# A change to a kernel

A Trainium2 kernel in Tile. Each change is traced through the code before it is run; then its result is given, and at the end why.

## The inputs

The reference program's inputs, by name, type and shape:

~~~text
x: float32 [2708, 128]
adj: float32 [2708, 2708]
L0_gnn_msg_w: float32 [128, 256]
L0_gnn_msg_b: float32 [128]
L0_gnn_upd_w: float32 [128, 256]
L0_gnn_upd_b: float32 [128]
L0_gnn_ln_w: float32 [128]
L0_gnn_ln_b: float32 [128]
L1_gnn_W_msg: float32 [128, 128]
L1_gnn_b_msg: float32 [128]
L1_gnn_W_q: float32 [128, 128]
L1_gnn_W_k: float32 [128, 128]
L1_gnn_gate_bias: float32 []
L1_gnn_W_upd: float32 [256, 128]
L1_gnn_b_upd: float32 [128]
L1_gnn_ln_gamma: float32 [128]
L1_gnn_ln_beta: float32 [128]
L2_gnn_W: float32 [128, 128]
L2_gnn_b: float32 [128]
L2_gnn_att_wl: float32 [128]
L2_gnn_att_wr: float32 [128]
L2_gnn_att_b: float32 [1]
L3_gnn_W: float32 [128, 128]
L3_gnn_b: float32 [128]
~~~

## The kernel

This version passes the check below. Parts that the changes do not touch are left out, as marked.

~~~python
import math
from contextlib import ExitStack
import numpy as np
import concourse.bass as bass
import concourse.tile as tile
from concourse import mybir
from concourse.masks import make_identity
from concourse._compat import with_exitstack
F32 = mybir.dt.float32
BF16 = mybir.dt.bfloat16
U32 = mybir.dt.uint32
AF = mybir.ActivationFunctionType
ALU = mybir.AluOpType
AX = mybir.AxisListType
PSUM = bass.MemoryType.PSUM
P = 128
BANK = 512
# ... lines 18 to 24 left out
def spans(start, stop, step):
    return [(a, min(a + step, stop)) for a in range(start, stop, step)]
@with_exitstack
def gnn_stack(ctx: ExitStack, tc: tile.TileContext, t, out: bass.AP):
    nc = tc.nc
    N, D = t["x"].shape
    assert D == P
    NT = -(-N // P)
    NFULL = N // P
    rows = [min(P, N - i * P) for i in range(NT)]
    adj, adjT = t["adj"], t["adjT"]
    const = ctx.enter_context(tc.tile_pool(name="const", bufs=1))
    keep = ctx.enter_context(tc.tile_pool(name="keep", bufs=1))
    ident = const.tile([P, P], F32, name="ident")
    make_identity(nc, ident)
# ... lines 40 to 56 left out
    if NFULL < NT:
        nc.sync.dma_start(out=x[:rows[-1], NT - 1, :], in_=t["x"][NFULL * P:, :])
    def wide(v, n=D):
        return v[:, :, None].to_broadcast([v.shape[0], v.shape[1], n])
    def over_tiles(r, n=NT, p=P):
        return r[:p, None, :].to_broadcast([p, n, r.shape[1]])
    def groups():
        g = [(a, b, P) for a, b in spans(0, NFULL, BANK // D)]
        if NFULL < NT:
            g.append((NFULL, NT, rows[-1]))
        return g
    class Values:
# ... lines 69 to 78 left out
        def mul(self, a, b):
            return self.tt(a, b, ALU.mult)
# ... lines 81 to 94 left out
        def sqrt(self, a):
            s = self.act(a, AF.Sqrt)
            q = self.mul(a, self.recip(s))
            return self.ts(self.add(s, q), 0.5, ALU.mult)
        def norm(self, sq):
            return self.sqrt(self.ts(sq, TINY * TINY, ALU.max))
        def shrink(self, n):
            return self.ts(self.recip(self.ts(n, TINY, ALU.max)), MAXNORM, ALU.mult, 1.0, ALU.min)
        def artanh_over(self, z):
            zc = self.ts(z, ZMAX, ALU.min)
            q = self.recip(self.ts(zc, -1.0, ALU.mult, 1.0, ALU.add))
            q = self.mul(self.ts(zc, 1.0, ALU.add), q)
            a = self.ts(self.act(q, AF.Ln), 0.5, ALU.mult)
            f = self.mul(a, self.recip(z))
            s = self.mul(z, z)
            p = self.ts(s, 1.0 / 9.0, ALU.mult, 1.0 / 7.0, ALU.add)
# ... lines 111 to 119 left out
    def scaled(dst, src, v):
        nc.vector.tensor_tensor(dst, src, wide(v), op=ALU.mult)
# ... lines 122 to 126 left out
    def normalize(dst, src, st, a, b, V):
        even, odd = st[:, a:b, 1], st[:, a:b, 4]
        d = V.tt(even, odd, ALU.subtract)
        q = V.new(d)
        nc.vector.scalar_tensor_tensor(q, d, 0.25, d, op0=ALU.mult, op1=ALU.mult)
        m = V.tt(st[:, a:b, 2], st[:, a:b, 5], ALU.add)
        nc.vector.scalar_tensor_tensor(q, m, 1.0 / D, q, op0=ALU.mult, op1=ALU.add)
        r = V.recip(V.sqrt(V.ts(q, LN_EPS, ALU.add)))
        mu = V.ts(V.tt(even, odd, ALU.add), 0.5, ALU.mult)
        off = V.new(d)
        nc.vector.scalar_tensor_tensor(off, mu, -1.0, r, op0=ALU.mult, op1=ALU.mult)
        for i in range(a, b):
            c = slice(i - a, i - a + 1)
            if i % 3 == 2:
                nc.scalar.activation(dst[:, i, :], src[:, i, :], AF.Identity, bias=off[:, c], scale=r[:, c])
            else:
                nc.vector.tensor_scalar(dst[:, i, :], src[:, i, :], r[:, c], off[:, c], op0=ALU.mult, op1=ALU.add)
    def resnorm(h, xb, g, st, V):
        st2 = V.pool.tile([P, NT, 6], F32, name=f"{V.tag}_st2")
        for a, b in runs():
            normalize(h, h, st, a, b, V)
            nc.vector.tensor_tensor(h[:, a:b, :], h[:, a:b, :], over_tiles(g, b - a), op=ALU.mult)
# ... lines 149 to 152 left out
    def transposed(dst, src, psum):
        for n, (a, b, r) in enumerate(groups()):
            ps = psum.tile([P, BANK], F32, name="ps")
            for i in range(a, b):
                nc.tensor.transpose(ps[:, (i - a) * P:(i - a) * P + r], src[:r, i, :], ident[:r, :r])
            w = (b - a - 1) * P + r
            (nc.scalar.copy if n % 2 else nc.vector.tensor_copy)(dst[:, a * P:a * P + w], ps[:, :w])
    def linear_T(dst, w, src, psum, bias=None):
        for a, b in spans(0, N, BANK):
            ps = psum.tile([P, BANK], F32, name="ps")
# ... lines 163 to 167 left out
    def sums(dst, a, b, r, terms, psum, bias):
        ps = psum.tile([P, BANK // D, D], F32, name="ps")
        for i in range(a, b):
            for k, (src, w) in enumerate(terms):
                nc.tensor.matmul(ps[:r, i - a, :], src[:, i * P:i * P + r], w,
                                 start=k == 0, stop=k == len(terms) - 1)
        nc.vector.tensor_tensor(dst, ps[:r, :b - a, :], over_tiles(bias, b - a, r), op=ALU.add)
    def linear_rows(dst, terms, psum, bias=None):
        nc.vector.memset(dst[:, NT - 1, :], 0.0)
        for a, b, r in groups():
            ps = psum.tile([P, BANK // D, D], F32, name="ps")
            for i in range(a, b):
                for k, (src, w) in enumerate(terms):
# ... lines 181 to 184 left out
            else:
                nc.vector.tensor_tensor(dst[:r, a:b, :], ps[:r, :b - a, :], over_tiles(bias, b - a, r), op=ALU.add)
    NB = 22
    JB = -(-N // NB)
    NFB = N // JB
    CAP, RG = 5, 25
    NC = P // RG
    LR = NC * RG
    LT = -(-N // LR)
    OV = 16
    EDGE = float(P)
    FP16 = mybir.dt.float16
    D_SCALE, A_SCALE = 2.0 ** 8, 2.0 ** 10
    HALF = P // 2
    HB = 8
    PB = BANK // P
    thirds = spans(0, NB, HB)
    def even(n):
        m = n // 16 * 16
        return [(0, m), (m, n)] if 0 < m < n else [(0, n)]
    with ExitStack() as l0:
        wp = l0.enter_context(tc.tile_pool(name="l0", bufs=1))
        aggT = wp.tile([P, LT * LR], F32, name="aggT")
        msg_s, msg_d = weight("L0_msg_wT", 0), weight("L0_msg_wT", P)
        upd_x, upd_a = weight("L0_upd_wT", 0), weight("L0_upd_wT", P)
        msg_b, msg_br = column("L0_gnn_msg_b"), across("L0_gnn_msg_b")
        upd_b, ln_w, ln_b = across("L0_gnn_upd_b"), across("L0_gnn_ln_w"), across("L0_gnn_ln_b")
        bad_n = wp.tile([1, 1], mybir.dt.int32, name="bad_n")
        with ExitStack() as msg:
            mp = msg.enter_context(tc.tile_pool(name="msg", bufs=1))
            dram = msg.enter_context(tc.tile_pool(name="tables", bufs=1, space=bass.MemoryType.DRAM))
            d_tab = dram.tile([NB * JB, D], F32, name="d_tab")
            s_tab = dram.tile([NT * P, D], F32, name="s_tab")
            sq_tab = dram.tile([2, NT * P, D], FP16, name="sq_tab")
            tri = mp.tile([JB, P], BF16, name="tri")
            one = mp.tile([P, RG], F32, name="one")
            nc.vector.tensor_add(one, ident[:, 0:RG], ident[:, RG:2 * RG])
            for k in range(2, CAP):
                nc.vector.tensor_add(one, one, ident[:, k * RG:(k + 1) * RG])
            same = mp.tile([P, P], FP16, name="same")
            nc.vector.memset(same, 0.0)
            nc.vector.tensor_copy(same[:2 * RG, :CAP * RG].rearrange("p (k i) -> p k i", k=CAP),
                                  one[:2 * RG, None, :].to_broadcast([2 * RG, CAP, RG]))
            nc.vector.tensor_copy(same[HALF:HALF + 2 * RG, :], same[:2 * RG, :])
            own = mp.tile([P, RG], F32, name="own")
            nc.vector.tensor_scalar(own, one, 1.0 / A_SCALE, None, op0=ALU.mult)
            spread = mp.tile([P, NC, 32], F32, name="spread")
            nc.vector.memset(spread, 0.0)
            fold = mp.tile([HALF, 32], F32, name="fold")
            nc.vector.tensor_add(fold, ident[:HALF, :32], ident[:HALF, 32:HALF])
            nc.vector.tensor_copy(spread[:, :, :RG], ident[:, :LR].rearrange("p (c i) -> p c i", c=NC))
            DA = D + RG
            dA = [mp.tile([JB, NB, NC, DA], FP16, name=f"dA{q}") for q in range(2)]
# ... lines 238 to 246 stand in the diff
                    out=trif[:, :JB], in_=trif[:, :JB], compare_op=ALU.is_gt, fill=0.0, base=0,
                    pattern=[[1, JB]], channel_multiplier=-1)
# ... lines 249 to 284 stand in the diff
                nc.gpsimd.memset(v[:, :, :, LR:], 0.0)
            for v in W_all:
                nc.gpsimd.memset(v, 0.0)
            lp = msg.enter_context(tc.tile_pool(name="load", bufs=3))
            ap_ = msg.enter_context(tc.tile_pool(name="rowsof", bufs=3))
            mk = msg.enter_context(tc.tile_pool(name="masks", bufs=2))
            sp = msg.enter_context(tc.tile_pool(name="ranks", bufs=3))
            op_ = msg.enter_context(tc.tile_pool(name="past", bufs=1))
            gp = msg.enter_context(tc.tile_pool(name="fetch", bufs=3))
            vp = msg.enter_context(tc.tile_pool(name="values", bufs=3))
            up = msg.enter_context(tc.tile_pool(name="sums", bufs=2))
            ep = msg.enter_context(tc.tile_pool(name="slots", bufs=5))
            p_misc = msg.enter_context(tc.tile_pool(name="ps_misc", bufs=1, space=PSUM))
            p_slot = msg.enter_context(tc.tile_pool(name="ps_slot", bufs=1, space=PSUM))
            p_out = msg.enter_context(tc.tile_pool(name="ps_out", bufs=1, space=PSUM))
            sl_all = [p_slot.tile([P, 2, BANK], F32, name=f"sl{n}") for n in range(3)]
            for v in sl_all:
# ... lines 302 to 307 stand in the diff
                    self.r = min(P, N - self.r0)
                    self.at, self.mask, self.rk, self.S = ([None for _ in thirds] for _ in range(4))
                    self.ps, self.ar, self.far, self.ix = {}, {}, {}, {}
                def when(self):
                    base = (self.t - 1) * NB
                    yield base + 8, self.load_s
                    for h, (b0, b1) in enumerate(thirds):
                        b = base + b0
                        yield b - 10, lambda h=h: self.load(h)
                        yield b - 1, lambda h=h: self.find(h)
                        at = (1, 3, 5, 7) if b1 - b0 == HB else (1, 2, 4, 5)
                        for n in range(2):
                            m = 2 * h + n
                            yield b + at[n], lambda h=h, n=n: self.rank(h, n)
                            yield b - 5 + 4 * n, lambda m=m: self.load_row(m)
                            yield b + at[2 + n], lambda m=m: self.rank_row(m)
                            yield b + at[2 + n], lambda m=m: self.past(m)
                            yield b + at[2 + n], lambda m=m: self.largest_of(m)
                        yield b + 9, lambda h=h: self.part0(h)
                        yield b + 10, lambda h=h: self.part1(h)
                        for k, wait in enumerate(((12, 13, 14, 15, 16), (8, 8, 9, 11, 11), (14, 15, 16, 17, 18))[h]):
# ... lines 329 to 334 stand in the diff
                        yield b + 2 + n * 9, lambda n=n: self.fetch(n)
# ... lines 336 to 345 stand in the diff
                        src = sq_tab[q, self.r0:self.r0 + LR, :].rearrange("(c i) d -> i c d", c=NC)
                        for k, (a, e) in enumerate(spans(0, NC, 3)):
                            p = k * HALF + q * RG
                            nc.sync.dma_start(out=self.s3[p:p + RG, :e - a, :], in_=src[:, a:e, :])
                def load(self, h):
                    r0, r = self.r0, self.r
                    a = self.at[h] = lp.tile([JB, HB, P], F32, name="at")
                    b0, b1 = thirds[h]
                    full = min(b1, NFB)
                    if r < P:
                        nc.vector.memset(a, 0.0)
                    elif full < b1:
                        nc.vector.memset(a[:, full - b0, :], 0.0)
                    src = adjT[b0 * JB:full * JB, r0:r0 + r].rearrange("(b p) i -> p b i", p=JB)
                    for p0, p1 in even(JB):
                        nc.sync.dma_start(out=a[p0:p1, :full - b0, :r], in_=src[p0:p1])
                    if full < b1:
                        for p0, p1 in even(N - NFB * JB):
                            nc.sync.dma_start(out=a[p0:p1, full - b0, :r],
                                              in_=adjT[NFB * JB + p0:NFB * JB + p1, r0:r0 + r])
                def find(self, h):
                    n = thirds[h][1] - thirds[h][0]
                    self.mask[h] = mk.tile([JB, HB, P], BF16, name="mask")
                    nc.vector.tensor_scalar(self.mask[h][:, :n, :], self.at[h][:, :n, :], 0.0, None,
                                            op0=ALU.not_equal)
                def rank(self, h, n):
                    if n == 0:
                        self.rk[h] = sp.tile([JB, HB, P], BF16, name="rk")
                    b = slice(n * PB, min((n + 1) * PB, thirds[h][1] - thirds[h][0]))
                    ps = p_misc.tile([P, PB, P], F32, name="ps")[:, :b.stop - b.start, :]
                    nc.tensor.matmul(ps, tri, self.mask[h][:, b, :], start=True, stop=True)
                    nc.scalar.copy(self.rk[h][:, b, :], ps[:JB])
                def group_adj(self, h):
                    n = thirds[h][1] - thirds[h][0]
                    return self.at[h][:, :n, :LR].rearrange("p b (c i) -> p b c i", c=NC)
                def part0(self, h):
                    nc.scalar.activation(dA[0][:, thirds[h][0]:thirds[h][1], :, D:], self.group_adj(h), AF.Copy,
                                         scale=A_SCALE)
                def part1(self, h):
                    b = slice(*thirds[h])
                    nc.vector.scalar_tensor_tensor(dA[1][:, b, :, D:], self.group_adj(h), A_SCALE,
                                                   dA[0][:, b, :, D:], op0=ALU.mult, op1=ALU.subtract)
                def slot(self, h, k):
# ... lines 389 to 391 left out
                    nc.vector.tensor_scalar(
                        self.S[h][:, :n, :, k * RG:(k + 1) * RG],
                        self.rk[h][:, :n, :LR].rearrange("p b (c i) -> p b c i", c=NC), EDGE + k, None,
                        op0=ALU.is_equal)
                def load_row(self, m):
                    b1 = min((m + 1) * PB, NB)
                    n_in = min(b1 * JB, N) - m * PB * JB
                    ar = self.ar[m] = ap_.tile([P, PB, JB], F32, name="ar")
                    if self.r < P:
                        nc.vector.memset(ar, 0.0)
                    elif n_in < (b1 - m * PB) * JB:
                        nc.vector.memset(ar.rearrange("p b j -> p (b j)")[:, n_in:(b1 - m * PB) * JB], 0.0)
                    nc.sync.dma_start(out=ar.rearrange("p b j -> p (b j)")[:self.r, :n_in],
                                      in_=adj[self.r0:self.r0 + self.r, m * PB * JB:m * PB * JB + n_in])
                def rank_row(self, m):
                    ps = self.ps[m] = p_misc.tile([P, PB, P], F32, name="ps")
                    for b in range(m * PB, min((m + 1) * PB, NB)):
                        nc.tensor.matmul(ps[:, b % PB, :JB + 1], self.mask[b // HB][:, b % HB, :], tri[:, :JB + 1],
                                         start=True, stop=True)
                def past(self, m):
                    if m == 0:
                        self.o = op_.tile([P, NB, JB], F32, name="o")
                        self.cand = vp.tile([P, NB // 2, 8], F32, name="cand")
                        self.count = vp.tile([P, NB], F32, name="count")
                    b = slice(m * PB, min((m + 1) * PB, NB))
                    n = b.stop - b.start
                    nc.vector.scalar_tensor_tensor(self.o[:, b, :], self.ps[m][:, :n, :JB], EDGE + CAP,
                                                   self.ar[m][:, :n, :], op0=ALU.is_ge, op1=ALU.mult)
                    nc.vector.tensor_scalar(self.count[:, b], self.ps[m][:, :n, JB], -float(CAP), 0.0,
                                            op0=ALU.add, op1=ALU.max)
                def largest_of(self, m):
                    for b in range(m * PB, min((m + 1) * PB, NB), 2):
                        nc.vector.max(self.cand[:, b // 2, :], self.o[:, b:b + 2, :].rearrange("p b j -> p (b j)"))
                def largest(self):
                    c = self.cand.rearrange("p g e -> p (g e)")
                    self.v = vp.tile([P, OV], F32, name="v")
                    for e in range(0, OV, 8):
                        nc.vector.max(self.v[:, e:e + 8], c)
                        if e + 8 < OV:
                            nc.vector.match_replace(c, self.v[:, e:e + 8], c, 0.0)
                def check(self):
                    some = vp.tile([P, OV], F32, name="some")
                    twin = vp.tile([P, OV], F32, name="twin")
                    n = vp.tile([P, 3], F32, name="n")
                    nc.vector.tensor_scalar(some, self.v, 0.0, None, op0=ALU.is_gt)
                    nc.vector.tensor_tensor(twin[:, 1:], self.v[:, 1:], self.v[:, :OV - 1], op=ALU.is_equal)
                    nc.vector.tensor_tensor(twin[:, 1:], twin[:, 1:], some[:, 1:], op=ALU.mult)
# ... lines 439 to 441 left out
                    nc.vector.tensor_tensor(n[:, 2:3], n[:, 2:3], n[:, 0:1], op=ALU.subtract)
                    nc.vector.tensor_tensor(bad[:, self.t:self.t + 1], n[:, 2:3], n[:, 1:2], op=ALU.add)
                def start_far(self, n):
                    g = self.far[n] = gp.tile([P, 8, D], F32, name="far")
                    nc.sync.dma_start(
                        out=g, in_=s_tab[self.r0:self.r0 + P, :][:, None, :].to_broadcast([P, 8, D]))
                def where(self, n):
                    ix = self.ix[n] = gp.tile([P, 8], U32, name="ix")
                    nc.vector.max_index(ix, self.v[:, n * 8:n * 8 + 8], self.o.rearrange("p b j -> p (b j)"))
                def fetch(self, n):
                    for k in range(8):
                        nc.gpsimd.indirect_dma_start(
                            out=self.far[n][:, k, :], out_offset=None, in_=d_tab[:, :],
                            in_offset=bass.IndirectOffsetOnAxis(ap=self.ix[n][:, k:k + 1], axis=0),
                            compute_op=ALU.add)
                def far_gelu(self, n):
                    nc.scalar.activation(self.far[n], self.far[n], AF.Gelu)
                def far_sum(self, k):
                    w, f = self.v[:, k:k + 1], self.far[k // 8][:, k % 8, :]
                    if k == 0:
                        self.extra = up.tile([P, D], F32, name="extra")
                        nc.vector.tensor_scalar(self.extra, f, w, None, op0=ALU.mult)
                    else:
                        nc.vector.scalar_tensor_tensor(self.extra, f, w, self.extra, op0=ALU.mult, op1=ALU.add)
                def turn(self):
                    ps = self.ps_t = p_misc.tile([P, PB, P], F32, name="ps")[:, :2, :].rearrange("p a b -> p (a b)")
                    a = self.agg
                    nc.tensor.matmul(ps[:, :32 * NC], self.extra, spread.rearrange("p c i -> p (c i)"),
                                     start=True, stop=False)
                    nc.tensor.matmul(ps[:, :P], a[:, 0, :], ident, start=False, stop=False)
                    nc.tensor.matmul(ps[:, P:32 * NC], a[:HALF, 1, :], fold, start=False, stop=True)
                def close(self):
                    nc.scalar.copy(aggT[:, self.r0:self.r0 + LR].rearrange("p (c i) -> p c i", c=NC),
                                   self.ps_t[:, :32 * NC].rearrange("p (c i) -> p c i", c=NC)[:, :, :RG])
                def pick(self, b, sl):
                    h, n = divmod(b, HB)
                    group = [sl[:, c // 3, c % 3 * DA:(c % 3 + 1) * DA] for c in range(NC)]
                    for c in range(NC):
                        for q in range(2):
                            nc.tensor.matmul(group[c], self.S[h][:, n, c, :], dA[q][:, b, c, :],
                                             start=c % 3 == 0 and q == 0, stop=False)
                    for k, (a, e) in enumerate(spans(0, NC, 3)):
                        p = slice(k * HALF, k * HALF + 2 * RG)
                        out = sl[:, k, :(e - a) * DA].rearrange("p (c e) -> p c e", c=e - a)[:, :, :D]
                        nc.tensor.matmul(out, same[p], self.s3[p, :e - a, :], start=False, stop=True)
                def add_up(self, pair):
                    if pair[0][0] == 0:
                        self.acc = p_out.tile([P, 2, D], F32, name="acc")
                    jobs = [(b, g, W, c, c * 32, 0) for b, g, _, W in pair for c in range(4)]
                    jobs += [(b, g, W, 4, b % 2 * 32, 1) for b, g, _, W in pair]
                    for b, g, W, c, q, k in jobs:
                        ends = b == NB - 1 and q >= HALF or b >= NB - 2 and k == 1
                        nc.tensor.matmul(self.acc[q:q + 32, k, :], W[:, c, :], g[:, c, :],
                                         start=b == 0 and k == 0, stop=ends)
                    if pair[-1][0] == NB - 1:
                        self.agg = up.tile([P, 2, D], F32, name="agg")
                        for k, m in ((0, P), (1, HALF)):
                            nc.scalar.activation(self.agg[:m, k, :], self.acc[:m, k, :], AF.Copy,
                                                 accum_out=tot[:m, self.t, k:k + 1])
# ... lines 501 to 507 stand in the diff
                    nc.vector.tensor_tensor(
                        W[:, :, :RG].rearrange("p (k c) i -> p k c i", k=2), columns_of(sl, D, DA),
                        own[:, None, None, :].to_broadcast([P, 2, 3, RG]), op=ALU.mult)
                late = []
                for block in range(LT * NB):
                    i, b = divmod(block, NB)
                    while steps and steps[0][0] < block:
                        steps.pop(0)[2]()
                    sl, W = sl_all[block % len(sl_all)], W_all[block % len(W_all)]
                    R[i].pick(b, sl)
                    g = ep.tile([P, 6, D], F32, name="g")
                    nc.scalar.activation(g.rearrange("p (k c) d -> p k c d", k=2), columns_of(sl, 0, D), AF.Gelu,
                                         scale=1.0 / D_SCALE)
                    if late:
                        weigh(*late[-1])
                    while steps and steps[0][0] == block:
                        steps.pop(0)[2]()
                    late.append((b, g, sl, W))
                    if len(late) == LAG + 2:
                        R[(block - LAG) // NB].add_up(late[:2])
                        late = late[2:]
                weigh(*late[-1])
                R[-1].add_up(late)
                for _, _, step in steps:
                    step()
            most = vp.tile([P, 1], F32, name="most")
            ones = vp.tile([P, 1], F32, name="ones")
            fine = vp.tile([P, LT], F32, name="fine")
            nc.vector.memset(ones, 1.0)
            nc.vector.tensor_tensor(fine, tot[:, :, 0], tot[:, :, 1], op=ALU.add)
            nc.vector.tensor_tensor(fine, fine, fine, op=ALU.is_equal)
            nc.vector.tensor_tensor(bad, bad, fine, op=ALU.subtract)
            nc.vector.tensor_scalar(bad, bad, 1.0, None, op0=ALU.add)
            nc.vector.tensor_reduce(most, bad, AX.X, ALU.add)
            ps = p_misc.tile([P, BANK // P, P], F32, name="ps")
# ... lines 543 to 545 left out
        with tc.If(n_bad > 0), ExitStack() as msg:
            mp = msg.enter_context(tc.tile_pool(name="all", bufs=1))
            ap_ = msg.enter_context(tc.tile_pool(name="adjrows", bufs=2))
            gp = msg.enter_context(tc.tile_pool(name="gelu", bufs=3))
            psum = msg.enter_context(tc.tile_pool(name="ps_l0", bufs=2, space=PSUM))
            pbc = msg.enter_context(tc.tile_pool(name="ps_bc", bufs=2, space=PSUM))
            sel = mp.tile([3 * RG, RG], BF16, name="sel")
            nc.vector.tensor_add(sel, ident[:3 * RG, 0:RG], ident[:3 * RG, RG:2 * RG])
            nc.vector.tensor_add(sel, sel, ident[:3 * RG, 2 * RG:3 * RG])
            xT = mp.tile([P, N], F32, name="xT")
            sT = mp.tile([P, N], F32, name="sT")
            dT = mp.tile([P, N], F32, name="dT")
            transposed(xT, x, psum)
            linear_T(sT, msg_s, xT, psum, bias=msg_b)
            linear_T(dT, msg_d, xT, psum)
            HALF_N = -(-N // 2)
            halves = spans(0, N, HALF_N)
            part = mp.tile([P, N, len(halves)], F32, name="part")
            for g0 in range(0, N, RG):
# ... lines 565 to 570 left out
                for n in (2 * RG, RG):
                    nc.gpsimd.tensor_tensor(a[:n, :], a[:n, :], s[:n, :], op=ALU.subtract)
                    nc.gpsimd.tensor_copy(s[:n, :], a[:n, :])
                for i in range(g0, min(g0 + RG, N)):
                    one = sel[:, i - r0:i - r0 + 1].to_broadcast([3 * RG, P])
                    g = gp.tile([P, N], F32, name="g")
                    nc.scalar.activation(g, dT, AF.Gelu, bias=sT[:, i:i + 1])
                    for h, (b0, b1) in enumerate(halves):
                        bc = pbc.tile([P, HALF_N], F32, name="bc")
                        for c0, c1 in spans(b0, b1, BANK):
                            nc.tensor.matmul(bc[:, c0 - b0:c1 - b0], one, s[:, c0:c1], start=True, stop=True)
                        nc.vector.scalar_tensor_tensor(
                            g[:, b0:b1], g[:, b0:b1], 1.0, bc[:, :b1 - b0], op0=ALU.mult, op1=ALU.mult,
                            accum_out=part[:, i, h:h + 1])
            nc.vector.tensor_add(aggT[:, :N], part[:, :, 0], part[:, :, 1])
        xT = l0.enter_context(tc.tile_pool(name="l0x", bufs=1)).tile([P, N], F32, name="xT")
        with tc.tile_pool(name="ps_xT", bufs=4, space=PSUM) as psum:
            transposed(xT, x, psum)
        with ExitStack() as upd:
            rp = upd.enter_context(tc.tile_pool(name="upd", bufs=1))
            psum = upd.enter_context(tc.tile_pool(name="ps_upd", bufs=4, space=PSUM))
# ... lines 592 to 595 left out
            nc.gpsimd.tensor_tensor(xb, x, over_tiles(ln_b), op=ALU.add)
            nc.vector.memset(h[:, NT - 1, :], 0.0)
            for a, b, r in groups():
                g = h[:r, a:b, :]
                sums(g, a, b, r, [(xT, upd_x), (aggT, upd_a)], psum, upd_b)
# ... lines 601 to 604 left out
    with ExitStack() as l1:
        wp = l1.enter_context(tc.tile_pool(name="l1", bufs=1))
        stream = l1.enter_context(tc.tile_pool(name="adj1", bufs=3))
        xT = wp.tile([P, N], F32, name="xT")
        qT = wp.tile([P, N], F32, name="qT")
        mT = wp.tile([P, N], F32, name="mT")
        aggT = wp.tile([P, N], F32, name="aggT")
# ... lines 612 to 615 left out
        msg_bc, msg_br = column("L1_gnn_b_msg"), across("L1_gnn_b_msg")
        gate_b = across("L1_gnn_gate_bias")
        upd_b, gamma, beta = across("L1_gnn_b_upd"), across("L1_gnn_ln_gamma"), across("L1_gnn_ln_beta")
        with ExitStack() as pre:
            psum = pre.enter_context(tc.tile_pool(name="ps_pre1", bufs=2, space=PSUM))
            wT = []
            for w in (w_q, w_k):
                ps = psum.tile([P, BANK], F32, name="ps")
                nc.tensor.transpose(ps[:, :P], w, ident)
                wT.append(wp.tile([P, P], F32, name=f"wT{len(wT)}"))
                nc.vector.tensor_copy(wT[-1], ps[:, :P])
            w_qk = wp.tile([P, P], F32, name="w_qk")
            ps = psum.tile([P, BANK], F32, name="ps")
            nc.tensor.matmul(ps[:, :P], wT[0], wT[1], start=True, stop=True)
            nc.vector.tensor_copy(w_qk, ps[:, :P])
            for a, b, r in groups():
                c = slice(a * P, (b - 1) * P + r)
                n = c.stop - c.start
                ps = psum.tile([P, BANK], F32, name="ps")
                for i in range(a, b):
                    nc.tensor.transpose(ps[:, (i - a) * P:(i - a) * P + r], x[:r, i, :], ident[:r, :r])
                nc.scalar.copy(xT[:, c], ps[:, :n])
                ps = psum.tile([P, BANK], F32, name="ps_m")
                nc.tensor.matmul(ps[:, :n], w_msg, xT[:, c], start=True, stop=True)
                nc.scalar.activation(mT[:, c], ps[:, :n], AF.Identity, bias=msg_bc)
                ps = psum.tile([P, BANK], F32, name="ps_q")
                nc.tensor.matmul(ps[:, :n], w_qk, mT[:, c], start=True, stop=True)
                nc.vector.tensor_copy(qT[:, c], ps[:, :n])
                sums(mrow[:r, a:b, :], a, b, r, [(xT, w_msg)], psum, msg_br)
            nc.gpsimd.tensor_tensor(xb, x, over_tiles(beta), op=ALU.add)
        with ExitStack() as att:
            gp = att.enter_context(tc.tile_pool(name="gates", bufs=2))
            pacc = att.enter_context(tc.tile_pool(name="ps_agg1", bufs=1, space=PSUM))
            plog = att.enter_context(tc.tile_pool(name="ps_log", bufs=2, space=PSUM))
            acc = pacc.tile([P, N], F32, name="acc")
            for j, r in enumerate(rows):
                at = stream.tile([P, N], F32, name="at")
                nc.sync.dma_start(out=at[:r, :], in_=adjT[j * P:j * P + r, :])
                w = gp.tile([P, N], F32, name="w")
                for a, b in spans(0, N, BANK):
                    lg = plog.tile([P, BANK], F32, name="lg")
                    nc.tensor.matmul(lg[:r, :b - a], mT[:, j * P:j * P + r], qT[:, a:b], start=True, stop=True)
                    nc.scalar.activation(w[:r, a:b], lg[:r, :b - a], AF.Sigmoid, bias=gate_b[:r, :],
                                         scale=1.0 / math.sqrt(D))
                nc.vector.tensor_mul(w[:r, :], w[:r, :], at[:r, :])
                nc.vector.tensor_mul(w[:r, :], w[:r, :], at[:r, :])
                for a, b in spans(0, N, BANK):
                    nc.tensor.matmul(acc[:, a:b], mrow[:r, j, :], w[:r, a:b], start=j == 0, stop=j == NT - 1)
            for a, b in spans(0, N, BANK):
                nc.vector.tensor_copy(aggT[:, a:b], acc[:, a:b])
        with ExitStack() as upd:
            rp = upd.enter_context(tc.tile_pool(name="upd1", bufs=1))
            psum = upd.enter_context(tc.tile_pool(name="ps_upd1", bufs=4, space=PSUM))
# ... lines 669 to 672 left out
            for a, b, r in groups():
                g = h[:r, a:b, :]
                sums(g, a, b, r, [(xT, upd_x), (aggT, upd_a)], psum, upd_b)
# ... lines 676 to 679 left out
    with ExitStack() as l2:
        wp = small
        dram = ctx.enter_context(tc.tile_pool(name="l2d", bufs=1, space=bass.MemoryType.DRAM))
# ... lines 683 to 692 left out
        def mobius_add(dst, a, y, sumv, aa, yy, tmp, V):
# ... lines 694 to 696 left out
            ba = V.ts(aa, -1.0, ALU.mult, 1.0, ALU.add)
            by = V.ts(yy, -1.0, ALU.mult, 1.0, ALU.add)
# ... lines 699 to 703 left out
        pairs = l2.enter_context(ExitStack())
# ... lines 705 to 712 left out
        nc.vector.tensor_scalar(off, ident, -1.0, 1.0, op0=ALU.mult, op1=ALU.add)
        with ExitStack() as pre:
            pp = pre.enter_context(tc.tile_pool(name="pre2", bufs=1))
            psum = pre.enter_context(tc.tile_pool(name="ps_pre2", bufs=4, space=PSUM))
            W = Values(pp, "w2_")
            xT = pp.tile([P, N], F32, name="xT")
            h = pp.tile([P, NT, D], F32, name="h")
            u = pp.tile([P, NT, D], F32, name="u")
            tmp = pp.tile([P, NT, D], F32, name="tmp")
            sv = pp.tile([P, NT, D], F32, name="sv")
            yb = pp.tile([P, NT, D], F32, name="yb")
# ... lines 724 to 726 left out
            transposed(xT, x, psum)
# ... lines 728 to 730 left out
            linear_rows(u, [(xT, w_T)], psum)
# ... lines 732 to 738 left out
            bsq = pp.tile([P, D], F32, name="bsq")
# ... lines 740 to 745 left out
            by = pp.tile([P, D], F32, name="by")
            nc.vector.tensor_scalar(by, bias, bk, None, op0=ALU.mult)
            nc.vector.tensor_copy(yb, over_tiles(by))
# ... lines 749 to 752 left out
            nc.vector.tensor_scalar(bv, x2, -1.0, 1.0, op0=ALU.mult, op1=ALU.add)
            rb = W.recip(bv)
            nc.vector.tensor_tensor(X0, W.ts(x2, 1.0, ALU.add), rb, op=ALU.mult)
            scaled(X, h, W.ts(rb, 2.0, ALU.mult))
            f = W.artanh_over(W.norm(x2))
            score = []
            for w in (att_l, att_r):
                nc.vector.tensor_tensor(tmp, h, over_tiles(w), op=ALU.mult)
                score.append(W.mul(f, W.rowsum(tmp)))
            sl = W.ts(score[0], att_b, ALU.add)
            nc.vector.tensor_copy(sr, score[1])
            prod = [pp.tile([P, NT, KP], F32, name=f"prod{k}") for k in range(2)]
            part = pp.tile([P, NT], BF16, name="part")
# ... lines 766 to 768 left out
            for q in range(3):
                nc.vector.tensor_copy(part, rest)
                for n in range(3):
                    nc.vector.tensor_copy(prod[0][:, :, 3 * q + n], part)
                    nc.vector.tensor_scalar(prod[1][:, :, 3 * n + q], part, -1.0, None, op0=ALU.mult)
                rest = W.tt(rest, part, ALU.subtract)
            transposed(XT, X, psum)
            jobs = [(slB, P, lambda i, r: sl[:r, i:i + 1].to_broadcast([r, P]))]
            jobs += [(aux[k], KP, lambda i, r, k=k: prod[k][:r, i, :]) for k in range(2)]
            for dst, m, src in jobs:
                for n, (a, b, r) in enumerate(groups()):
                    ps = psum.tile([P, BANK], F32, name="ps")
                    for i in range(a, b):
                        nc.tensor.transpose(ps[:m, (i - a) * P:(i - a) * P + r], src(i, r), ident[:r, :r])
                    w = (b - a - 1) * P + r
                    (nc.scalar.copy if n % 2 else nc.vector.tensor_copy)(dst[:, a * P:a * P + w], ps[:m, :w])
# ... lines 785 to 787 left out
        assert all(b - a <= 3 * BANK for a, b in halves)
        G = 3
        V0T = wp.tile([P, 2, BANK], F32, name="V0T")
        nc.vector.memset(V0T, 0.0)
        with ExitStack() as att:
# ... lines 793 to 797 left out
            pacc = att.enter_context(tc.tile_pool(name="ps_acc2", bufs=1, space=PSUM))
            pg = att.enter_context(tc.tile_pool(name="ps_g", bufs=4, space=PSUM))
            class Pair:
                acc = {}
                def __init__(self, hf, j):
                    self.hf, self.j, self.r = hf, j, rows[j]
# ... lines 804 to 814 left out
                def gram(self, on_vector):
                    self.m = self.new(pm, "m")
                    for a, b in spans(0, self.w, BANK):
                        ps = pg.tile([P, BANK], F32, name="ps")[:self.r, :b - a]
# ... lines 819 to 821 left out
                        if on_vector:
                            nc.vector.tensor_scalar(self.m[:, a:b], ps, -1.0, 0.0, op0=ALU.mult, op1=ALU.max)
                        else:
                            nc.scalar.activation(self.m[:, a:b], ps, AF.Relu, scale=-1.0)
# ... lines 826 to 831 left out
                def sinh(self):
                    nc.vector.scalar_tensor_tensor(self.u, self.u, LESS_ONE, self.r_, op0=ALU.add, op1=ALU.mult)
# ... lines 834 to 843 left out
                def times_d(self):
                    nc.vector.scalar_tensor_tensor(self.m, self.m, DMAX, self.w_, op0=ALU.min, op1=ALU.mult)
                def over_sinh(self):
                    nc.vector.tensor_mul(self.m, self.m, self.r_)
                def add_up(self):
                    first, last = self.j == 0, self.j == NT - 1
                    if first:
                        Pair.acc = (pacc.tile([P, 3 * BANK], F32, name="accV"),
                                    pacc.tile([P, BANK], F32, name="accO"))
                    accV, accO = Pair.acc
                    pieces = spans(0, self.w, BANK)
                    for a, b in pieces:
                        nc.tensor.matmul(accV[:, a:b], X[:self.r, self.j, :], self.m[:, a:b], start=first, stop=last)
                    for k, (a, b) in enumerate(pieces):
                        nc.tensor.matmul(accO[32 * k:32 * k + 1, :b - a], X0[:self.r, self.j:self.j + 1],
                                         self.m[:, a:b], start=first, stop=last)
                    if last:
                        VT = pr.tile([P, HW], F32, name="r")[:, :self.w]
                        for k, (a, b) in enumerate(pieces):
                            copy = nc.scalar.copy if k % 2 else nc.vector.tensor_copy
                            copy(VT[:, a:b], accV[:, a:b])
                            copy(V0T[32 * k:32 * k + 1, self.hf, :b - a], accO[32 * k:32 * k + 1, :b - a])
# ... lines 866 to 870 left out
            with tc.manual_schedule():
                for v in trio(0):
                    v.load()
                for step in range(-1, len(trios) + 1):
                    now, after, done = trio(step), trio(step + 1), trio(step - 1)
# ... lines 876 to 881 left out
                    if step < 0:
# ... lines 883 to 887 left out
                    if step >= 0:
# ... lines 889 to 909 left out
                    gram(trio(step + 2), 0)
                    for v in now:
                        v.over_sinh()
    HELD = min(NT, 10)
    held = ctx.enter_context(tc.tile_pool(name="adj3", bufs=1))
    kept = {}
    with ExitStack() as fin:
        fp = fin.enter_context(tc.tile_pool(name="fin2", bufs=1))
        V = Values(fp, "v2_")
        psum = fin.enter_context(tc.tile_pool(name="ps_fin2", bufs=3, space=PSUM))
# ... lines 920 to 931 left out
        for a, b, r in groups():
            ps = psum.tile([P, BANK // D, D], F32, name="ps")
            for i in range(a, b):
                nc.tensor.transpose(ps[:r, i - a, :], VT[:, i * P:i * P + r], ident)
            nc.vector.tensor_copy(u[:r, a:b, :], ps[:r, :b - a, :])
        for hf, (c0, c1) in enumerate(halves):
            ps = psum.tile([P, BANK // P, P], F32, name="ps")
            for n in range(BANK // P):
                nc.tensor.transpose(ps[:, n, :], V0T[:, hf, n * P:(n + 1) * P], ident)
            n_t = -(-(c1 - c0) // P)
            for k in range(0, n_t, BANK // P):
                m = min(BANK // P, n_t - k)
# ... lines 944 to 947 left out
        nc.vector.tensor_tensor(tmp, h, u, op=ALU.mult)
        kh = V.tt(V.rowsum(tmp), V0, ALU.subtract)
        scaled(u, u, V.ts(bv, 0.5, ALU.mult))
# ... lines 951 to 972 left out
    with ExitStack() as l3:
        wp = l3.enter_context(tc.tile_pool(name="l3", bufs=1))
        STREAM = 3
        stream = l3.enter_context(tc.tile_pool(name="adj3s", bufs=STREAM))
        pacc = l3.enter_context(tc.tile_pool(name="ps_acc3", bufs=1, space=PSUM))
        psum = l3.enter_context(tc.tile_pool(name="ps_l3", bufs=2, space=PSUM))
# ... lines 979 to 988 left out
        def neighbours(src, order, have):
            acc = pacc.tile([P, N], F32, name="acc")
            for n, j in enumerate(order):
                r = rows[j]
                at = have.get(j)
                if at is None:
                    at = last[j] = stream.tile([P, N], F32, name="at")
                    nc.sync.dma_start(out=at[:r, :], in_=adjT[j * P:j * P + r, :])
                for a, b in spans(0, N, BANK):
                    nc.tensor.matmul(acc[:, a:b], src[:r, j, :], at[:r, a:b], start=n == 0, stop=n == NT - 1)
            return acc
        def swish(acc, then):
            for n, (a, b, r) in enumerate(reversed(groups())):
                c = slice(a * P, (b - 1) * P + r)
                (nc.scalar.copy if n % 2 else nc.vector.tensor_copy)(nT[:, c], acc[:, c])
                g = x1[:r, a:b, :]
                sums(g, a, b, r, [(nT, w3)], psum, b3)
                nc.scalar.activation(gate[:r, a:b, :], g, AF.Sigmoid)
                nc.vector.tensor_tensor(g, g, gate[:r, a:b, :], op=ALU.mult)
                then(a, b)
        far = list(range(HELD, NT))
        last = {}
        acc = neighbours(x, mixed(list(range(HELD)), far), kept)
        swish(acc, lambda a, b: None)
        back = far[::-1]
# ... lines 1014 to 1020 left out
        for a, b in reversed(runs()):
# ... lines 1022 to 1025 left out
            if m < b:
                nc.sync.dma_start(out=out[m * P:, :], in_=x[:rows[-1], m, :])
# ... lines 1028 to 1049 left out
~~~

## The check

Each version is built for the chip and then run in the instruction-level simulator with its race detector on. The run must end, and the outputs must be finite and agree with the reference within bounds. A version can fail by a data race, a semaphore race, a deadlock, NaN or inf, wrong values, a read of memory that it has not written, or a refusal by the build. The simulator fills memory that was never written with NaN and refuses most reads of bytes that still belong to an earlier tile. Tile gives a tile its slot at its first write; tiles of one tag take their slots in the order in which the code first writes them, while other ready work may be reordered; a deadlock over slots is found when the kernel is built.

## Change 1, to the kernel above

~~~diff
--- before.py
+++ after.py
@@ -238,9 +238,7 @@
             bad = mp.tile([P, LT], F32, name="bad")
             tot = mp.tile([P, LT, 2], F32, name="tot")
             nc.gpsimd.memset(tot, 0.0)
-            with ExitStack() as pre:
-                pp = pre.enter_context(tc.tile_pool(name="pre0", bufs=1))
-                psum = pre.enter_context(tc.tile_pool(name="ps_pre0", bufs=4, space=PSUM))
+            with tc.tile_pool(name="pre0", bufs=1) as pp:
                 trif = pp.tile([JB, P], F32, name="trif")
                 nc.vector.memset(trif, 1.0)
                 nc.gpsimd.affine_select(
@@ -249,36 +247,6 @@
                 nc.vector.scalar_tensor_tensor(
                     trif[:, :JB], ident[:JB, :JB], EDGE, trif[:, :JB], op0=ALU.mult, op1=ALU.add)
                 nc.vector.tensor_copy(tri, trif)
-                xT = pp.tile([P, N], F32, name="xT")
-                s = pp.tile([P, NT, D], F32, name="s")
-                d = pp.tile([JB, NB, D], F32, name="d")
-                s_q = [pp.tile([P, NT, D], FP16, name=f"s_q{q}") for q in range(2)]
-                transposed(xT, x, psum)
-                def halves_of(hi, lo, v, scale):
-                    nc.scalar.activation(hi, v, AF.Copy, scale=scale)
-                    nc.vector.scalar_tensor_tensor(lo, v, scale, hi, op0=ALU.mult, op1=ALU.subtract)
-                nc.vector.memset(d[:, NB - 1, :], 0.0)
-                nc.vector.memset(s[:, NT - 1, :], 0.0)
-                blocks = [(a, b, JB) for a, b in spans(0, NFB, BANK // D)]
-                if NFB < NB:
-                    blocks.append((NFB, NB, N - NFB * JB))
-                for n, (a, b, r) in enumerate(blocks):
-                    ps = psum.tile([P, BANK // D, D], F32, name="ps")
-                    for i in range(a, b):
-                        nc.tensor.matmul(ps[:r, i - a, :], xT[:, i * JB:i * JB + r], msg_d, start=True, stop=True)
-                    (nc.scalar.copy if n % 2 else nc.vector.tensor_copy)(d[:r, a:b, :], ps[:r, :b - a, :])
-                    halves_of(dA[0][:, a:b, 0, :D], dA[1][:, a:b, 0, :D], d[:, a:b, :], D_SCALE)
-                    for v in dA:
-                        nc.vector.tensor_copy(v[:, a:b, 1:, :D],
-                                              v[:, a:b, 0:1, :D].to_broadcast([JB, b - a, NC - 1, D]))
-                for p0, p1 in even(JB):
-                    nc.sync.dma_start(out=d_tab.rearrange("(b p) d -> p b d", p=JB)[p0:p1], in_=d[p0:p1])
-                for a, b, r in groups():
-                    sums(s[:r, a:b, :], a, b, r, [(xT, msg_s)], psum, msg_br)
-                    halves_of(s_q[0][:, a:b, :], s_q[1][:, a:b, :], s[:, a:b, :], D_SCALE)
-                for q in range(2):
-                    nc.sync.dma_start(out=sq_tab[q].rearrange("(n p) d -> p n d", p=P), in_=s_q[q])
-                nc.sync.dma_start(out=s_tab.rearrange("(n p) d -> p n d", p=P), in_=s)
             S_all = [mp.tile([JB, HB, NC, P], FP16, name=f"S{n}") for n in range(3)]
             W_all = [mp.tile([P, 6, 32], F32, name=f"W{n}") for n in range(5)]
             for v in S_all:
@@ -302,6 +270,59 @@
                 nc.vector.memset(v, 0.0)
             def columns_of(sl, a, b):
                 return sl[:, :, :3 * DA].rearrange("p k (c e) -> p k c e", c=3)[:, :, :, a:b]
+            xT = aggT
+            def turn_x():
+                for n, (a, b) in enumerate(spans(0, NT, 4)):
+                    ps = sl_all[n // 2][:, n % 2, :]
+                    for i in range(a, b):
+                        r = rows[i]
+                        nc.tensor.transpose(ps[:, (i - a) * P:(i - a) * P + r], x[:r, i, :], ident[:r, :r])
+                    w = min(b * P, N) - a * P
+                    (nc.scalar.copy if n % 2 else nc.vector.tensor_copy)(xT[:, a * P:a * P + w], ps[:, :w])
+            def prepare(n):
+                b0, b1 = 4 * n, min(4 * n + 4, NB)
+                ps = sl_all[(n + 1) % 3].rearrange("p k (b d) -> p k b d", d=D)
+                d = ep.tile([P, 6, D], F32, name="g")[:JB, :b1 - b0, :]
+                if N < b1 * JB:
+                    nc.vector.memset(d, 0.0)
+                for b in range(b0, b1):
+                    r = min(JB, N - b * JB)
+                    nc.tensor.matmul(ps[:r, 0, b - b0, :], xT[:, b * JB:b * JB + r], msg_d, start=True, stop=True)
+                    if r < JB:
+                        nc.vector.tensor_copy(d[:r, b - b0, :], ps[:r, 0, b - b0, :])
+                full = min(b1, NFB) - b0
+                nc.vector.tensor_copy(d[:, :full, :], ps[:JB, 0, :full, :])
+                hi, lo = (v[:, b0:b1, :, :D] for v in dA)
+                nc.scalar.activation(hi, d[:, :, None, :].to_broadcast([JB, b1 - b0, NC, D]), AF.Copy, scale=D_SCALE)
+                nc.vector.scalar_tensor_tensor(lo[:, :, 0, :], d, D_SCALE, hi[:, :, 0, :], op0=ALU.mult,
+                                               op1=ALU.subtract)
+                nc.gpsimd.tensor_copy(lo[:, :, 1:, :], lo[:, :, 0:1, :].to_broadcast([JB, b1 - b0, NC - 1, D]))
+                rows_of_d = d_tab.rearrange("(b p) d -> p b d", p=JB)
+                for p0, p1 in even(JB):
+                    nc.sync.dma_start(out=rows_of_d[p0:p1, b0:b1, :], in_=d[p0:p1])
+                room = gp.tile([P, 8, D], F32, name="far")
+                a0, a1 = 4 * n, min(4 * n + 4, NT)
+                s = room[:, :a1 - a0, :]
+                if N < a1 * P:
+                    nc.vector.memset(s, 0.0)
+                for a, b, r in groups():
+                    if a0 <= a < a1:
+                        for i in range(a, b):
+                            nc.tensor.matmul(ps[:r, 1, i - a0, :], xT[:, i * P:i * P + r], msg_s, start=True, stop=True)
+                        nc.vector.tensor_tensor(s[:r, a - a0:b - a0, :], ps[:r, 1, a - a0:b - a0, :],
+                                                over_tiles(msg_br, b - a, r), op=ALU.add)
+                parts = room[:, 4:, :].rearrange("p i d -> p (i d)").bitcast(FP16)
+                parts = parts.rearrange("p (q i d) -> p q i d", q=2, d=D)[:, :, :a1 - a0, :]
+                nc.scalar.activation(parts[:, 0], s, AF.Copy, scale=D_SCALE)
+                nc.vector.scalar_tensor_tensor(parts[:, 1], s, D_SCALE, parts[:, 0], op0=ALU.mult, op1=ALU.subtract)
+                for q in range(2):
+                    nc.sync.dma_start(out=sq_tab[q, a0 * P:a1 * P, :].rearrange("(n p) d -> p n d", p=P),
+                                      in_=parts[:, q])
+                nc.sync.dma_start(out=s_tab[a0 * P:a1 * P, :].rearrange("(n p) d -> p n d", p=P), in_=s)
+            def preparation():
+                yield -NB - 9, turn_x
+                for n, b in enumerate((-24, -14, -10, -6, -2, 2)):
+                    yield b, lambda n=n: prepare(n)
             class Rows:
                 def __init__(self, t):
                     self.t, self.r0 = t, t * LR
@@ -329,6 +350,9 @@
                             yield b + wait, lambda h=h, k=k: self.slot(h, k)
                     b = base + NB
                     yield b, self.largest
+                    yield b + 6, self.check
+                    if self.t == 0:
+                        b += 4
                     for n in range(OV // 8):
                         yield b - 1 + n * 9, lambda n=n: self.start_far(n)
                         yield b + 1 + n * 2, lambda n=n: self.where(n)
@@ -336,10 +360,8 @@
                         yield b + 15 + n * 13, lambda n=n: self.far_gelu(n)
                         for k in range(8):
                             yield b + 17 + n * 13 + k // 2, lambda n=n, k=k: self.far_sum(n * 8 + k)
-                    yield b + 6, self.check
-                    b = base + 2 * NB + 14
-                    yield b, self.turn
-                    yield b, self.close
+                    yield b + 36, self.turn
+                    yield b + 36, self.close
                 def load_s(self):
                     self.s3 = up.tile([P, 3, D], FP16, name="s3")
                     for q in range(2):
@@ -501,7 +523,7 @@
             LAG = 3
             assert NC == 5 and NB % 2 == 0
             R = [Rows(i) for i in range(LT)]
-            steps = sorted(((g, n, step) for n, (g, step) in enumerate(x for v in R for x in v.when())),
+            steps = sorted(((g, n, step) for n, (g, step) in enumerate(x for v in [preparation(), *(v.when() for v in R)] for x in v)),
                            key=lambda x: x[:2])
             with tc.manual_schedule():
                 def weigh(b, g, sl, W):
~~~

### Trace

1. The hunks in order.
 - Hunk 1: pool `pre0` keeps only `trif`; `ps_pre0` goes.
 - Hunk 2: the block that filled `dA`, `d_tab`, `sq_tab` and `s_tab` before the block loop goes.
 - Hunk 3: `xT = aggT`. `turn_x` and `prepare(n)` use `sl_all` (PSUM), `ep` tag `g` (5 slots), `gp` tag `far` (3 slots), `dA` and the three tables. `preparation` issues them at -31, -24, -14, -10, -6, -2 and 2.
 - Hunk 4: `check` moves up, and `if self.t == 0: b += 4` shifts `start_far`, `where`, `fetch`, `far_gelu` and `far_sum`.
 - Hunk 5: `turn` and `close` go to `b + 36`.
 - Hunk 6: `steps` merges `preparation()` ahead of the `Rows` generators.

2. Hunks 1 and 2. `tri` is still built from `trif`. The names `xT`, `s` and `d` that the removed block made are all made again inside `prepare`. The later `xT = l0.enter_context(...)` rebinds the closure's name only after every step has been called. Closed.

3. `turn_x`. `spans(0, NT, 4)` gives at most 6 groups if NT ≤ 24, which also suits six `prepare` calls; `ps = sl_all[n // 2][:, n % 2, :]` then indexes 0 to 2. A group is at most 512 fp32, one bank. Each transpose stands alone, so a later clear of written-bits in the bank harms no sum. `xT` has `LT * LR` ≥ N columns, and reads stop at N. Closed.

4. Does `prepare` spoil a later `pick`? Calls 0 to 4 run before block 0. Call 5 runs at block 2, after `weigh(*late[-1])` for block 1, and uses `sl_all[(5 + 1) % 3]`, that is `sl_all[0]`. Block 0 held it; its Gelu and its weigh at block 1 are already issued. Block 3 takes it next, and `start=c % 3 == 0 and q == 0` opens each bank over all 128 output partitions. The sixth column group (bank 1, c = 2) now keeps finite leftovers in place of zeros. Gelu reads them into `g[:, 5, :]`, but the jobs in `add_up` name only c 0 to 4. No fault there.

5. Are the tables ready? `load_s` for t = 0 is at -22 + 8 = -14 and reads rows 0 to 124; `prepare(0)` at -24 wrote 0 to 511. For t = 1 it is at 8, after call 5. `start_far(0)` for t = 0 is now at 3 and its `fetch` at 6, after block 2. `pick` of block b reads `dA[q][:, b]`, filled by call b // 4; blocks 20 and 21 need call 5. `close` for t = 0 overwrites `aggT` at 40, long after the last read of `xT`. The tables are in order.

6. `prepare` operands. `room[:, 4:, :]` is 512 fp32, or 1024 fp16, which is 2 x 4 x 128. The GpSimd copy touches SBUF only. PSUM is read by Vector alone there, one PSUM operand per instruction. `d` and `s` are zeroed where a tail is short. Closed.

7. `ep` has 5 slots. At block 2 the live tiles are g0, g1, g2 and d, four. At block 4, g0 to g3 are live and `add_up` frees g0 and g1 only after the Gelu of block 4; d's readers were issued at block 2, so its slot is the fifth, if slots come from a free pool. That leaves no cycle here. `far`: t = 0 takes slots at 3 and 12, t = 1 at 21 and 30; t = 0's first ends at 4 + 17 + 3 = 24. Three suffice.

8. The shift by 4 also moves readers of `self.o`. That tile comes from `op_ = ... tc.tile_pool(name="past", bufs=1)`: one slot. Its readers after `largest_of` are `where(n)`, with `nc.vector.max_index(ix, ..., self.o...)`. For t = 0, base = -22, b = 0, then b = 4. `yield b + 1 + n * 2` puts `where(0)` at 5 and `where(1)` at 7.

9. When does t = 1 first write its own `o`? base = 0; for h = 0, `thirds[0]` is (0, 8), so `at = (1, 3, 5, 7)`, and `yield b + at[2 + n]` gives `past(0)` at block 5. It runs `self.o = op_.tile(...)` and then the `scalar_tensor_tensor` into `self.o[:, b, :]`, on Vector. Within block 5 the sort key `(g, n)` puts t = 0's `where(0)` first, then t = 1's `past(0)`. `where(1)` follows two blocks later.

10. Could the order be harmless? Before the change `where` for t = 0 stood at 1 and 3, both before 5. For t = 1 it stands at 23 and 25, and t = 2's `past(0)` at 27, also clear. Only the shifted t = 0 crosses. At block 5 the single slot still belongs to t = 0's `o`, which `where(1)` must read. So `past(0)` of t = 1 waits for that release, while `where(1)` stands behind it on the same Vector queue. The Trainium skill's PSUM page states that VectorE's queue is strict FIFO. The steps are issued inside `with tc.manual_schedule():`, which by its name keeps the written order, so nothing lifts `where(1)` over `past(0)`. Could a second slot help? `bufs=1` leaves none. The wait closes on itself whatever N is, as long as LT ≥ 2; the `HELD` and `far` split of the last layer implies far more tiles.

11. The rest. `v` has three slots in `vp`: t = 0's lives from 0 to about 37, t = 1's starts at 22 and t = 2's at 44. `ix` of t = 0 is used at 5 to 15. `extra` starts at 21 and 39 with two slots. `turn` at `b + 36` equals the old `base + 2 * NB + 14`, and 40 for t = 0 follows its last `far_sum` at 4 + 30 + 3 = 37. `check` at 6 reads `v` and not `o`. These hold.

12. Weighing. The new preparation traces clean. The moved `where(1)` of t = 0 at block 7 against t = 1's `past(0)` at block 5 over the one-slot pool `past` is a cycle on every run in written order. It should be met as the build assigns slots, before any value is computed. The remaining doubt is whether the manual schedule lets a ready instruction pass a blocked one. The forecast is a slot deadlock.

Verdict before the run: it deadlocks (chance of passing: 7 in 100).

### Result

The version deadlocked.

~~~text
DeadlockException: Deadlock detected!
Tile o_613 (needed by I-616, InstTensorScalarPtr from kernel.py::440) is waiting for a slot of tag 'o' (without tag= or offset=, a tile's tag is its name) of pool 'past' (bufs=1); all of that tag's slots are held by o_268.
Tile ps_703 (needed by I-704, InstMatmult from kernel.py::431) is waiting for a slot of tag 'ps' (without tag= or offset=, a tile's tag is its name) of pool 'ps_misc' (bufs=1); all of that tag's slots are held by ps_608.
If the tiles on a line above must be live at the same time, raise bufs= for their tag or give some of them another tag.
  line 1068, in kernel: with tile.TileContext(nc) as tc:
~~~

## Trying a fix

Steps 8 to 10 found this: `o_268` is t = 0's tile, `o_613` t = 1's, needed by `past(0)`. `ps_608`, which that blocked read must release, holds back `ps_703`. `where` must return to blocks 1 and 3; the fetches can keep their shift.

~~~diff
--- before.py
+++ after.py
@@ -356,5 +356,5 @@
                     for n in range(OV // 8):
                         yield b - 1 + n * 9, lambda n=n: self.start_far(n)
-                        yield b + 1 + n * 2, lambda n=n: self.where(n)
+                        yield base + NB + 1 + n * 2, lambda n=n: self.where(n)
                         yield b + 2 + n * 9, lambda n=n: self.fetch(n)
                         yield b + 15 + n * 13, lambda n=n: self.far_gelu(n)
~~~

For t = 0 `where` now runs at 1 and 3, after `largest` at 0 and before t = 1's `past(0)` at 5, so the one `o` slot is free in time. `ix` lives longer, yet two tiles fit in three slots until the fetches at 6 and 15. Other t are unchanged. The main remaining risk is a fault in the new preparation that the build error hid, such as the `g` slots or a table read; the recount finds none. Chance of passing: 85 in 100.

The patched version passed the check.

The run confirms that both waits are gone once `where` for t = 0 is back at blocks 1 and 3; it does not prove the new preparation hunk by hunk, nor was the patched version run on a chip. The patch cures the fault: `where(1)` releases `o` before `past(0)` of t = 1 asks for it. It gives up only the shift of `where`; the other shifted steps keep theirs, and no other printed place needs mending.

## Why change 1 failed

With `bufs=1`, the last reader of one `o` has to be issued ahead of the first write of the next. The rule comes from the pool's one slot and the step order under `manual_schedule`, and the failed build and the passing run bear it out. Before the change, t = 0's `where` stood at blocks 1 and 3, ahead of t = 1's `past(0)` at 5.

On a chip. The build stops while the instructions are being ordered, so no program exists and nothing reaches a chip.

The trace in hindsight. Steps 8 to 10 decided it, and they hold. One side remark is false: step 2 says that `xT`, `s` and `d` are all made again inside `prepare`, but `xT = aggT` stands outside it, ahead of `turn_x`; only `s` and `d` are made inside. Nothing in the forecast rests on that. The result bears out step 10's guess that `manual_schedule` "keeps the written order", which rested on the name alone, and answers the doubt of step 12: `where(1)` was not lifted over the blocked write. The trace did not name the `ps` slot of the message's second line, which follows from the first wait. Step 11's "`check` at 6 reads `v` and not `o`" rested partly on left-out lines of `check`. The slot and table findings of steps 3 to 7 are not contradicted by the patched version, which keeps those lines.

To carry over. When a change delays steps of a hand-ordered pipeline, compare the block of each tile's last reader with the block where the next iteration first writes that tag. With `bufs=1` the last reader must be issued first when it and that write stand on the same engine's queue in written order, including in a special case for the first iteration.
